# A change to a kernel

A Trainium2 kernel in raw Bass. Each change is traced through the code before it is run; then its result is given, and at the end why.

## The inputs

From the reference program:

~~~python
kernel_name = 'mk_macaron_d1_jaxref_r2_6da5e8'
~~~

The reference program's inputs, by name, type and shape:

~~~text
L0_attn_x: float32 [8, 1024, 512]
L0_attn_Wq: float32 [512, 512]
L0_attn_bq: float32 [512]
L0_attn_Wk: float32 [512, 512]
L0_attn_bk: float32 [512]
L0_attn_Wv: float32 [512, 512]
L0_attn_bv: float32 [512]
L0_attn_Wo: float32 [512, 512]
L0_attn_bo: float32 [512]
L0_ffn_w_router: float32 [512, 32]
L0_ffn_w_gate: float32 [32, 512, 512]
L0_ffn_w_up: float32 [32, 512, 512]
L0_ffn_w_down: float32 [32, 512, 512]
~~~

## The kernel

This version passes the check below. Parts that the changes do not touch are left out, as marked.

~~~python
import concourse.bass as bass
from concourse import mybir
from contextlib import ExitStack
F32 = mybir.dt.float32
F32R = mybir.dt.float32r
BF16 = mybir.dt.bfloat16
I32 = mybir.dt.int32
U32 = mybir.dt.uint32
ALU = mybir.AluOpType
ACT = mybir.ActivationFunctionType
AX = mybir.AxisListType
P = 128
B, L, D = 8, 1024, 512
T = B * L
NH, HD = 16, 32
# ... lines 16 to 27 left out
def past(count):
    return max(count, 0) if isinstance(count, int) else count
# ... lines 30 to 46 left out
    def pair(i, more=True):
        body(i, 0, (i, 1), (i + 1, 0) if more else None)
        body(i, 1, (i + 1, 0) if more else None, (i + 1, 1) if more else None)
# ... lines 50 to 53 left out
def rounds_deep(eng, n, body):
    def pair(i, left=2):
        rs = [(i + k // 2, k % 2) if k // 2 <= left else None for k in range(6)]
        body(i, 0, rs[0:5])
        body(i, 1, rs[1:6])
# ... lines 59 to 78 left out
        self.sem, self.steps = sem, steps
# ... lines 80 to 90 left out
    def sb(self, name, shape, dt=F32):
# ... lines 92 to 96 left out
    def sem(self, name):
        self.sems.append(self.ctx.enter_context(self.nc.semaphore(f"{self.name}_{name}")))
        return self.sems[-1]
    def pair(self, make, name, *a):
        return [make(f"{name}_{i}", *a) for i in range(2)]
# ... lines 102 to 118 left out
def route(nc, name, moved, x_in, wr, cst, base_out, table, attn=None):
    S = Space(nc, name)
    sb, ps, sem = S.sb, S.ps, S.sem
    NX = 4
    NA = 3
    with S.ctx:
        ident = sb("ident", [P, P])
# ... lines 126 to 159 left out
        seen = sb("seen", [P, E])
# ... lines 161 to 166 left out
        s_memset = sem("s_memset")
# ... lines 168 to 215 left out
        def _(sp):
            def load(r):
                sp.wait_ge(s_xn, past(TJ * (r - NX + 1)))
                sp.wait_ge(s_base, past(TJ * (r - NX + 1)))
                sp.dma_start(x[r % NX][:, :, :], x_ap(x_in, r)).then_inc(s_x[r % NX], 16)
            def load_ao(r):
                sp.wait_ge(s_op, past(TJ * (r - NA + 1)))
# ... lines 223 to 233 left out
            sp.dma_start(ident[:, :], cst["ident"]).then_inc(s_const, 16)
# ... lines 235 to 241 left out
            sp.wait_ge(s_memset, 5)
# ... lines 243 to 259 left out
        def _(pool):
            nc.gpsimd.memset(ones[:, :], 1.0).then_inc(s_memset, 1)
            nc.gpsimd.memset(unset[:, :, 0:1], T).then_inc(s_memset, 1)
            nc.gpsimd.memset(unset[:, :, 1:META], 0).then_inc(s_memset, 1)
            nc.gpsimd.memset(eps[:, :], EPS).then_inc(s_memset, 1)
            nc.gpsimd.memset(run[:, :], 0.0).then_inc(s_memset, 1)
            pool.wait_ge(s_unset, 16)
            for r in range(NG):
                par = r % 2
                pool.wait_ge(s_slots, r + 1)
                for j in range(TJ):
                    nc.gpsimd.indirect_dma_start(
                        out=table[0:NOSLOT, :], out_offset=bass.IndirectOffsetOnAxis(ap=slot_i[par][:, j:j + 1], axis=0),
# ... lines 273 to 277 left out
        def _(act):
            act.wait_ge(s_memset, 5)
# ... lines 280 to 282 left out
            def copies(r, js):
                for j in js:
                    n = TJ * r + j
                    act.wait_ge(s_tp, n + 1)
                    act.wait_ge(s_logits, past(n - 1))
                    nc.scalar.activation(xnT[j % 2][:, :, :], tp[j % 2][:, :, :], ACT.Copy).then_inc(s_xnT, 1)
# ... lines 289 to 316 left out
        def _(dve):
            dve.wait_ge(s_memset, 5)
# ... lines 319 to 330 left out
            def measure(r, js):
# ... lines 332 to 335 left out
                for j in js:
# ... lines 337 to 342 left out
                    dve.wait_ge(s_mv, past(n - 1))
# ... lines 344 to 348 left out
            def normalise(r):
# ... lines 350 to 355 left out
                dve.wait_ge(s_tp, past(TJ * r - TJ))
# ... lines 357 to 360 left out
                dve.wait_ge(s_base, past(TJ * (r - 1)))
# ... lines 362 to 384 left out
            def gates(r):
                dve.wait_ge(s_exp, r + 1)
                pick.link(nc.vector.tensor_reduce(out=den[:, :], in_=ex[:, :, :], axis=AX.X, op=ALU.add))
                pick.link(nc.vector.reciprocal(gate[:, :], den[:, :]))
                dve.wait_ge(s_onehot, r + 1)
                pick.link(nc.vector.tensor_reduce(out=seen[:, :], in_=onehot[:, :, :].rearrange("p j e -> p e j"),
                                                  axis=AX.X, op=ALU.add))
            def slots(r):
# ... lines 393 to 398 left out
                place.link(nc.vector.tensor_reduce(out=pos[:, :], in_=picked[:, :, :], axis=AX.X, op=ALU.add))
# ... lines 400 to 445 left out
        def _(pe):
            if attn:
                pe.wait_ge(s_wo, 2)
            def project(r, j):
                n = TJ * r + j
                pe.wait_ge(s_ao[r % NA], 16 * 2 * (r // NA + 1))
                pe.wait_ge(s_x2, past(n - TJ + 1))
                for k in range(KD):
                    last = matmul3(nc, op[j][:, :], [a[:, k, j * P:(j + 1) * P] for a in ao[r % NA]],
                                   [w[:, k, :] for w in wo], k == 0, k == KD - 1)
                last.then_inc(s_op, 1)
            def turn(r, j):
                n = TJ * r + j
                pe.wait_ge(s_xn, n + 1)
                pe.wait_ge(s_xnT, past(n - 1))
                for k in range(KD):
                    last = nc.tensor.transpose(tp[j % 2][:, k, :], xn[r % 2][:, j, k * P:(k + 1) * P], ident[:, :])
                last.then_inc(s_tp, 1)
            def products(r, j):
# ... lines 465 to 467 left out
                for k in range(KD):
                    last = nc.tensor.matmul(logits[:, j, :], xnT[j % 2][:, k, :], wr_sb[:, k, :],
                                            start=k == 0, stop=k == KD - 1)
                last.then_inc(s_logits, 1)
            def positions(r):
# ... lines 473 to 476 left out
                for j in range(TJ):
# ... lines 478 to 480 left out
                    last = nc.tensor.matmul(posp[:, j, :], ones[:, :], run[:, :], start=False, stop=True)
                last.then_inc(s_pos, 1)
# ... lines 483 to 487 left out
            pe.wait_ge(s_memset, 5)
# ... lines 489 to 503 left out
def experts(nc, name, moved, rows, table, wg, wu, wd, cst):
    S = Space(nc, name)
    sb, ps, sem = S.sb, S.ps, S.sem
    DEPTH = 4
    FULL = C // P
    REST = C - FULL * P
    HALF = D // 2
# ... lines 511 to 513 left out
    with S.ctx:
        ident = sb("ident", [P, P])
# ... lines 516 to 554 left out
        def ahead(i, b, k):
            return i + (b + k) // DEPTH, (b + k) % DEPTH
# ... lines 557 to 571 left out
        def _(sp):
            def load_raw(i, b, ws):
                e, par = number(i, b), b % 2
                for w in ws:
                    sp.wait_ge(s_hi, past(3 * (e - 2) + w + 1))
                    sp.wait_ge(s_lo, past(3 * (e - 2) + w + 1))
                    if w == 2:
                        sp.wait_ge(s_y, past(CT * (e - 1)))
# ... lines 580 to 588 left out
            def step(i, b, left):
                if left >= 2:
                    load_raw(*ahead(i, b, 2), range(3))
                if left >= 3:
                    load_meta(*ahead(i, b, 3))
            load_meta(0, 0)
            load_raw(0, 0, (0,))
            sp.dma_start(ident[:, :], cst["ident"]).then_inc(s_const, 16)
# ... lines 597 to 604 left out
        def _(pool):
# ... lines 606 to 608 left out
            def gather(i, b):
# ... lines 610 to 615 left out
                for c in range(FULL):
                    nc.gpsimd.indirect_dma_start(
                        out=piece(xg[b], c), out_offset=None, in_=rows,
                        in_offset=bass.IndirectOffsetOnAxis(ap=meta[b][:, c, 0:1], axis=0),
                        bounds_check=T - 1, oob_is_err=False).then_inc(s_xg[b], 16)
                pool.wait_ge(s_half, e + 1)
                nc.gpsimd.indirect_dma_start(
                    out=piece(xg[b], FULL), out_offset=None, in_=half_rows,
                    in_offset=bass.IndirectOffsetOnAxis(ap=half_i[b][:, 0:1], axis=0),
                    bounds_check=2 * T - 1, oob_is_err=False).then_inc(s_xg[b], 16)
            def scatter(i, b):
                e = number(i, b)
                pool.wait_ge(s_yc, CT * (e + 1))
                for c in range(FULL):
                    nc.gpsimd.indirect_dma_start(
                        out=rows, out_offset=bass.IndirectOffsetOnAxis(ap=meta[b][:, c, 0:1], axis=0),
                        in_=piece(xg[b], c), in_offset=None,
                        bounds_check=T - 1, oob_is_err=False).then_inc(s_out[b], 16)
                nc.gpsimd.indirect_dma_start(
                    out=half_rows, out_offset=bass.IndirectOffsetOnAxis(ap=half_i[b][:, 0:1], axis=0),
                    in_=piece(xg[b], FULL), in_offset=None,
                    bounds_check=2 * T - 1, oob_is_err=False).then_inc(s_out[b], 16)
            def step(i, b, left):
                if left >= 2:
                    gather(*ahead(i, b, 2))
# ... lines 641 to 646 left out
        def hi_weight(act, w, i, b):
            e, par = number(i, b), b % 2
            act.wait_ge(s_raw[w][par], 16 * (turns(i, b) + 1))
            act.wait_ge(s_gu, past(KF * (e - 1)))
            act.wait_ge(s_y, past(CT * (e - 1)))
            nc.scalar.activation(split[w][par][0][:, :, :], raw[w][par][:, :, :], ACT.Copy).then_inc(s_hi, 1)
# ... lines 653 to 658 left out
        def _(act):
            def hi_x(i, b, m):
# ... lines 661 to 663 left out
                nc.scalar.activation(chunks(xT[0], m, 0, FULL * P), turned(m, False), ACT.Copy).then_inc(s_xh, 1)
                nc.scalar.activation(chunks(xT[0], m, FULL * P, C), turned(m, True), ACT.Copy).then_inc(s_xh, 1)
            def step(i, b, left):
                e = number(i, b)
                nxt = ahead(i, b, 1)
                for f in range(KF):
                    n = KF * e + f
                    act.wait_ge(s_gu, n + 1)
                    act.wait_ge(s_af, past(n - 1))
                    nc.scalar.activation(sg[f % 2][:, :], gp[f % 2][:, :], ACT.Silu).then_inc(s_sg, 1)
                    if left and f < 2:
                        hi_weight(act, f, *nxt)
                if left:
# ... lines 677 to 686 left out
        def _(dve):
# ... lines 688 to 711 left out
            def step(i, b, left):
                e = number(i, b)
                nxt = ahead(i, b, 1)
                for f in range(KF):
                    n = KF * e + f
                    dve.wait_ge(s_sg, n + 1)
                    dve.wait_ge(s_al, past(n - 1))
# ... lines 719 to 726 left out
                    if left and f == 0:
                        lo_weight(dve, 0, *nxt)
                    if left and f == 1:
                        normalise(*nxt)
                    if left and f == 2:
                        lo_weight(dve, 1, *nxt)
                if left:
                    lo_x(*nxt, 0)
                add_y(i, b, 0)
                if left:
# ... lines 737 to 739 left out
                if left:
# ... lines 741 to 749 left out
        def _(pe):
            pe.wait_ge(s_const, 16)
            def turn(i, b, m):
# ... lines 753 to 755 left out
                for h in range(2):
                    k = KH * h + m
                    for c in range(FULL):
                        nc.tensor.transpose(tp[:, h, c * P:(c + 1) * P],
                                            xn[:, c * D + k * P:c * D + (k + 1) * P], ident[:, :])
                nc.tensor.transpose(tp[:, 0, FULL * P:(FULL + 1) * P],
                                    xn[:, FULL * D + m * P:FULL * D + (m + 1) * P], ident[:, :]).then_inc(s_tp, 1)
            def gate_up(i, b):
                e, par = number(i, b), b % 2
                for f in range(KF):
                    n = KF * e + f
                    pe.wait_ge(s_af, past(n - 1))
                    for w, out in ((0, gp), (1, up)):
                        if f == 0:
                            pe.wait_ge(s_lo, 3 * e + w + 1)
                        for m in range(KH):
                            if f == 0 and w == 0:
                                pe.wait_ge(s_xl, KD * e + 2 * m + 2)
                            for h in range(2):
                                k = KH * h + m
                                last = matmul3(nc, out[f % 2][:, :],
# ... lines 777 to 779 left out
                    last.then_inc(s_gu, 1)
            def down(i, b, c):
# ... lines 782 to 785 left out
                pe.wait_ge(s_yc, past(n - 1))
                for f in range(KF):
                    if c == 0:
                        pe.wait_ge(s_al, KF * e + f + 1)
                    last = matmul3(nc, yp[c % 2][:, :],
                                   [a[:, f, c * P:(c + 1) * P] for a in aT],
                                   [s[:, f, :] for s in split[2][par]], f == 0, f == KF - 1)
                last.then_inc(s_y, 1)
            def down_rest(i, b):
# ... lines 795 to 797 left out
                for f in range(KF):
                    for h in range(2):
                        last = nc.tensor.matmul(yp[FULL % 2][h * REST:(h + 1) * REST, 0:HALF],
                                                af[:, f, FULL * P:C], raw[2][par][:, f, h * HALF:(h + 1) * HALF],
                                                start=f == 0, stop=f == KF - 1)
                last.then_inc(s_y, 1)
            def step(i, b, left):
                nxt = ahead(i, b, 1)
                if left:
                    turn(*nxt, 0)
                down(i, b, 0)
                if left:
# ... lines 810 to 812 left out
                if left:
# ... lines 814 to 818 left out
def qkv(nc, name, x_in, wT, bias, cst, q_out, k_out, v_out):
    S = Space(nc, name)
    sb, ps, sem = S.sb, S.ps, S.sem
    NB = 4
    NQ = 2 * KD
    NU = NQ // 2
    HALF = HD // 2
    with S.ctx:
        ident = sb("ident", [P, P])
# ... lines 828 to 847 left out
        v = [sb(f"v{j}", [P, NH, HD]) for j in range(TJ)]
# ... lines 849 to 856 left out
        s_memset = sem("s_memset")
# ... lines 858 to 882 left out
        def _(sp):
            def load(i, par):
                sp.wait_ge(s_xa, past(TJ * (2 * i + par - 1)))
# ... lines 886 to 900 left out
            sp.dma_start(ident[:, :], cst["ident"]).then_inc(s_ident, 16)
# ... lines 902 to 926 left out
        def _(pool):
            nc.gpsimd.memset(eps[:, :], EPS).then_inc(s_memset, 1)
# ... lines 929 to 950 left out
        def _(act):
            act.wait_ge(s_memset, 1)
# ... lines 953 to 956 left out
            def hi_w(m):
                act.wait_ge(s_wraw[m], 16)
                nc.scalar.activation(w[m][0][:, :, :], wraw[m][:, :, :], ACT.Copy).then_inc(s_wh, 1)
            def hi_x(i, par, j):
                n = TJ * (2 * i + par) + j
                act.wait_ge(s_tp, n + 1)
                act.wait_ge(s_vp, past(TJ * (2 * i + par - 1)))
                nc.scalar.activation(xT[par][0][:, :, j * P:(j + 1) * P], tp[j % 2][:, :, :],
                                     ACT.Copy).then_inc(s_xh, 1)
            def hi_q(i, par, t):
# ... lines 967 to 970 left out
                nc.scalar.activation(qh[t % NB][:, :], q[:, :], ACT.Copy).then_inc(s_qh, 1)
# ... lines 972 to 988 left out
        def _(dve):
            dve.wait_ge(s_ident, 16)
            dve.wait_ge(s_memset, 1)
# ... lines 992 to 995 left out
            def measure(i, par, js):
                r = 2 * i + par
                dve.wait_ge(s_x[par], 16 * (i + 1))
                for j in js:
                    dve.wait_ge(s_mv, past(TJ * r + j - 1))
# ... lines 1001 to 1024 left out
            def multiply(i, par, t):
# ... lines 1026 to 1029 left out
                if t % 2 == 0:
                    dve.wait_ge(s_ql, past(n - 2))
# ... lines 1032 to 1058 left out
            measure(0, 0, (2, 3))
            normalise(0, 0)
            lo_w(ORDER[0])
            for j in range(TJ):
                lo_x(0, 0, j)
            for m in ORDER[1:]:
                lo_w(m)
            measure(0, 1, (0, 1))
            dve.wait_ge(s_const, 16 * N_CONST)
            rounds_ahead(dve, NG, step)
        @block.tensor
        def _(pe):
            pe.wait_ge(s_ident, 16)
            def turn(i, par, j):
                n = TJ * (2 * i + par) + j
                pe.wait_ge(s_xa, n + 1)
                pe.wait_ge(s_xl, past(n - 1))
                for k in range(KD):
                    last = nc.tensor.transpose(tp[j % 2][:, k, :], xa[:, j, k * P:(k + 1) * P], ident[:, :])
                last.then_inc(s_tp, 1)
            def project(i, par, t):
                n = NQ * (2 * i + par) + t
                pe.wait_ge(s_mul, past(2 * (n - NB + 1)))
                m, c = t // KD, t % KD
                if isinstance(n, int) and n in (0, KD):
                    pe.wait_ge(s_w, ORDER.index(m) + 1)
                for k in range(KD):
                    last = matmul3(nc, pp[t % NB][:, :], [s[:, k, c * P:(c + 1) * P] for s in w[m]],
                                   [s[:, k, :] for s in xT[par]], k == 0, k == KD - 1)
                last.then_inc(s_pp, 1)
            def values(i, par, j):
                n = TJ * (2 * i + par) + j
                pe.wait_ge(s_v, past(n - 1))
                if isinstance(n, int) and n == 0:
                    pe.wait_ge(s_w, ORDER.index(2) + 1)
                for k in range(KD):
                    last = matmul3(nc, vp[j % 2][:, :], [s[:, k, j * P:(j + 1) * P] for s in xT[par]],
                                   [s[:, k, :] for s in w[2]], k == 0, k == KD - 1)
                last.then_inc(s_vp, 1)
            def step(i, par, nxt, far):
                r = 2 * i + par
                pe.wait_ge(s_xl, TJ * (r + 1))
                for u in range(NU):
                    for t in (2 * u, 2 * u + 1):
                        project(i, par, t)
                        if nxt and t >= KD:
                            turn(*nxt, t - KD)
                    values(i, par, u)
            for j in range(TJ):
                turn(0, 0, j)
            rounds_ahead(pe, NG, step)
def attention(nc, name, q_in, k_in, v_in, cst, ao_out, sums, inverse):
    S = Space(nc, name)
    sb, ps, sem = S.sb, S.ps, S.sem
    NP = B * NH // 2
    KT = L // P
    HALF = L // 2
    SCALE = 1.0 / float(HD) ** 0.5
    CH = 4 * KT
    NM = CH + 1
    NG2 = KT // 2
    NB = 3
    DEPTH = 4
    RING = 8
    TURN = 3
    ROW = TURN + 2
    FIRST = KT - TURN
    NA, NZ = 10, 3
    ZT = 2 * L // P
    ADDED = (0, 2, 6, 8)
    JOINED = 4
    PLACE = (0, 1, 1, 2)
    READY = (6, 8, 10)
    TOTALS = {0: 0, 2: 1, 3: 2}
    with S.ctx:
        ident = sb("ident", [P, P])
        ones = sb("ones", [P, HD])
        qst = [sb(f"q{b}", [P, 2, L], F32R) for b in range(DEPTH)]
        kst = [sb(f"k{b}", [P, 2, L], F32R) for b in range(DEPTH)]
        v = [sb(f"v{b}", [P, KT, 2, HD]) for b in range(DEPTH)]
# ... lines 1139 to 1145 stand in the diff
        z = S.pair(sb, "z", [P, HALF])
        zt = S.pair(sb, "zt", [P, ZT])
        zi = S.pair(sb, "zi", [P, HALF])
        st = [ps(f"st{n}", [P, HALF]) for n in range(NB)]
        mx = [ps(f"mx{n}", [P, HALF]) for n in range(NB)]
        op = ps("op", [P, HALF])
        zp = ps("zp", [P, HALF])
        s_const = sem("s_const")
        s_memset = sem("s_memset")
        s_in = [sem(f"s_in{b}") for b in range(DEPTH)]
# ... lines 1156 to 1162 stand in the diff
        s_v = sem("s_v")
        s_z = sem("s_z")
        s_o = sem("s_o")
        s_zo = sem("s_zo")
        s_on = sem("s_on")
        s_oh = sem("s_oh")
        s_ol = sem("s_ol")
        s_o_stored = S.pair(sem, "s_o_stored")
        s_z_stored = sem("s_z_stored")
        s_zt = sem("s_zt")
        s_inv = sem("s_inv")
        s_inv_stored = sem("s_inv_stored")
        s_zi = sem("s_zi")
        block = S.block()
        N_OUT = 8
        N_IN = 3 + 3 + 1
        def tile(h, c):
            return slice((2 * h + c) * HD, (2 * h + c + 1) * HD)
        def prior(n):
            return n - NB if n >= NB else max(m for m in range(CH) if m % NB == n) - CH
        def half(c):
            return slice(c * HALF, (c + 1) * HALF)
        def ahead(i, b, k):
            return i + (b + k) // DEPTH, (b + k) % DEPTH
        @block.sync
        def _(sp):
            sp.dma_start(ident[:, :], cst["ident"]).then_inc(s_const, 16)
            def load(i, b):
                p = DEPTH * i + b
                sp.wait_ge(s_st, past(CH * (p - DEPTH + 1)))
                src = (bass.ds(p * (2 * HD), 2 * HD), slice(None))
                for blk, part in enumerate((0, 0, 1)):
                    sp.dma_start(qst[b][blk * HD:(blk + 1) * HD, :, :].bitcast(F32),
                                 q_in[part, src[0], :].rearrange("(h d) q -> d h q", h=2)).then_inc(s_in[b], 16)
                for blk, part in enumerate((0, 1, 0)):
                    sp.dma_start(kst[b][blk * HD:(blk + 1) * HD, :, :].bitcast(F32),
                                 k_in[part, src[0], :].rearrange("(h d) q -> d h q", h=2)).then_inc(s_in[b], 16)
                sp.wait_ge(s_v, past(KT * (p - DEPTH + 1)))
                sp.dma_start(v[b][:, :, :, :].rearrange("p t h c -> p t (h c)"), v_in[bass.ds(p, 1), :, :].rearrange(
                    "o (t p) c -> p (o t) c", p=P)).then_inc(s_in[b], 16)
            def pair_rows(ap, p):
                return ap[2 * p:2 * p + 2, :]
            def give_sums(p):
                sp.wait_ge(s_zo, p + 1)
                for h in range(2):
                    for c in range(2):
                        sp.dma_start(sums[2 * p + h:2 * p + h + 1, half(c)],
                                     z[p % 2][(2 * h + c) * HD:(2 * h + c) * HD + 1, :]).then_inc(s_z_stored, 16)
                sp.wait_ge(s_z_stored, 16 * 4 * (p + 1))
                sp.dma_start(zt[p % 2][:, :], pair_rows(sums, p).rearrange(
                    "h (b t) -> (h b) t", t=ZT)).then_inc(s_zt, 16)
            def take_inverse(p):
                sp.wait_ge(s_inv, p + 1)
                sp.dma_start(pair_rows(inverse, p).rearrange("h (b t) -> (h b) t", t=ZT),
                             zt[p % 2][:, :]).then_inc(s_inv_stored, 16)
                sp.wait_ge(s_inv_stored, 16 * (p + 1))
                sp.wait_ge(s_on, past(p - 1))
                for h in range(2):
                    for c in range(2):
                        sp.dma_start(zi[p % 2][tile(h, c), :], inverse[2 * p + h:2 * p + h + 1, half(c)].broadcast_to(
                            [HD, HALF])).then_inc(s_zi, 16)
            def store(p):
                sp.wait_ge(s_ol, p + 1)
                for part, src in enumerate((oh, ol)):
                    for h in range(2):
                        for c in range(2):
                            sp.dma_start(ao_out[part, p * (2 * HD) + h * HD:p * (2 * HD) + (h + 1) * HD, half(c)],
                                         src[p % 2][tile(h, c), :].bitcast(F32)).then_inc(s_o_stored[p % 2], 16)
            def step(i, b, left):
                p = DEPTH * i + b
                if p > 0:
                    give_sums(p - 1)
                if left >= 3:
                    load(*ahead(i, b, 3))
                if p > 0:
                    take_inverse(p - 1)
                if p > 1:
                    store(p - 2)
            for b in range(3):
                load(0, b)
            rounds_out(DEPTH, NP, step)
            give_sums(NP - 1)
            store(NP - 2)
            take_inverse(NP - 1)
            store(NP - 1)
            for par in range(2):
# ... lines 1249 to 1260 stand in the diff
                    pool.wait_ge(s_z, past(NZ * (p - 1) + g + 1))
                if g == 2:
                    pool.wait_ge(s_add, NA * p + JOINED + h + 1)
                if g == 3:
                    pool.wait_ge(s_z, NZ * p)
                nc.gpsimd.tensor_tensor(out=pairsum[h][PLACE[g]][:, :], in0=pr[h][2 * g % RING][:, :],
                                        in1=pr[h][(2 * g + 1) % RING][:, :], op=ALU.add).then_inc(s_add, 1)
            def join(p, h):
                pool.wait_ge(s_add, NA * p + ADDED[1] + h + 1)
                nc.gpsimd.tensor_tensor(out=pairsum[h][0][:, :], in0=pairsum[h][0][:, :],
                                        in1=pairsum[h][1][:, :], op=ALU.add).then_inc(s_add, 1)
            def scale(p):
                pool.wait_ge(s_o, p + 1)
                pool.wait_ge(s_zi, 16 * 4 * (p + 1))
                nc.gpsimd.tensor_tensor(out=o[p % 2][:, :], in0=o[p % 2][:, :], in1=zi[p % 2][:, :],
                                        op=ALU.mult).then_inc(s_on, 1)
            def rest(p):
                pool.wait_ge(s_oh, p + 1)
                nc.gpsimd.tensor_tensor(out=ol[p % 2][:, :], in0=o[p % 2][:, :], in1=oh[p % 2][:, :].bitcast(F32),
                                        op=ALU.subtract).then_inc(s_ol, 1)
            def step(i, b, left):
                p = DEPTH * i + b
                for g in range(NG2):
                    for h in range(2):
                        add(p, g, h)
                    if g == 0 and p > 1:
                        scale(p - 2)
                    if g == 1:
                        for h in range(2):
                            join(p, h)
                        if p > 1:
                            rest(p - 2)
            rounds_out(DEPTH, NP, step)
            for p in (NP - 2, NP - 1):
                scale(p)
                rest(p)
        @block.scalar
        def _(act):
            def exps(p, kt, x):
                h, c = x // 2, x % 2
                if c == 0:
                    act.wait_ge(s_v, past(KT * p + kt - RING + 1))
                    act.wait_ge(s_add, past(NA * (p if kt >= RING else p - 1) + ADDED[(kt - RING) // 2 % NG2] + h + 1))
# ... lines 1304 to 1313 stand in the diff
                nc.scalar.activation(o[p % 2][:, :], op[:, :], ACT.Copy).then_inc(s_o, 1)
            def copy_z(p):
                act.wait_ge(s_z, NZ * (p + 1))
                act.wait_ge(s_z_stored, past(16 * 4 * (p - 1)))
                nc.scalar.activation(z[p % 2][:, :], zp[:, :], ACT.Copy).then_inc(s_zo, 1)
            def hi_o(p):
                act.wait_ge(s_on, p + 1)
                act.wait_ge(s_o_stored[p % 2], 16 * N_OUT * (p // 2))
                nc.scalar.activation(oh[p % 2][:, :], o[p % 2][:, :], ACT.Copy).then_inc(s_oh, 1)
            def step(i, b, left):
                p = DEPTH * i + b
                for kt in range(KT):
                    for x in range(4):
                        exps(p, kt, x)
                        if p > 0 and (kt, x) == (0, 1):
                            copy_o(p - 1)
                        if p > 0 and (kt, x) == (3, 1):
# ... lines 1331 to 1340 stand in the diff
            for p in (NP - 2, NP - 1):
                hi_o(p)
# ... lines 1343 to 1349 stand in the diff
                    dve.wait_ge(s_max, NM * p)
                for h in range(2):
                    for c in range(2):
                        n = 4 * qt + 2 * h + c
                        dve.wait_ge(s_mx, CH * p + n + 1)
                        nc.vector.tensor_reduce(out=halves[:, h, qt, c:c + 1], in_=mx[n % NB][:, :], axis=AX.X,
                                                op=ALU.max).then_inc(s_max, 1)
            def join(i, b):
# ... lines 1358 to 1369 stand in the diff
            def step(i, b, left):
                p = DEPTH * i + b
                for qt in range(FIRST, KT):
                    if left:
                        maxima(*ahead(i, b, 1), qt)
                if left:
                    join(*ahead(i, b, 1))
                for qt in range(FIRST):
                    if left >= 2:
# ... lines 1379 to 1390 stand in the diff
            invert(NP - 1)
# ... lines 1392 to 1398 stand in the diff
                if n == 0:
                    pe.wait_ge(s_in[b], 16 * N_IN * (i + 1))
                pe.wait_ge(s_max, past(NM * p + prior(n) + (1 if n >= NB else 0)))
                nc.tensor.matmul(mx[n % NB][:, :], qst[b][0:3 * HD, h, qt * P:(qt + 1) * P],
                                 kst[b][0:3 * HD, h, half(c)], start=True, stop=True).then_inc(s_mx, 1)
            def row(i, b):
# ... lines 1405 to 1420 stand in the diff
            def products(p, b, kt):
                pe.wait_ge(s_exp, CH * p + 4 * kt + 4)
                if kt == 0:
                    pe.wait_ge(s_o, p)
                for h in range(2):
                    for c in range(2):
                        last = nc.tensor.matmul(op[tile(h, c), :], v[b][:, kt, h, :], pr[h][kt % RING][:, half(c)],
                                                start=kt == 0, stop=kt == KT - 1)
                last.then_inc(s_v, 1)
            def totals(p, g):
# ... lines 1431 to 1438 stand in the diff
                                                start=g == 0, stop=g == NZ - 1)
                last.then_inc(s_z, 1)
            def step(i, b, left):
                p = DEPTH * i + b
                nxt = ahead(i, b, 1)
                before = i + b > 0
                for kt in range(KT):
                    if kt in (2, 3) and before:
                        totals(p - 1, TOTALS[kt])
                    if kt == ROW and left:
                        row(*nxt)
                    if kt > 0:
                        products(p, b, kt - 1)
                    elif before:
                        products(p - 1, (b - 1) % DEPTH, KT - 1)
                    if kt == 0 and before:
                        totals(p - 1, TOTALS[kt])
                    for x in range(4):
                        if x == 0:
                            scores(p, b, kt, 3)
                        elif kt + 1 < KT:
                            scores(p, b, kt + 1, x - 1)
                        elif left:
                            scores(p + 1, nxt[1], 0, x - 1)
                        if kt < TURN and left:
                            rough(*nxt, 4 * (FIRST + kt) + x)
                        if kt >= TURN and left >= 2:
                            rough(*ahead(i, b, 2), 4 * (kt - TURN) + x)
            for n in range(CH):
                rough(0, 0, n)
            row(0, 0)
            for n in range(4 * FIRST):
                rough(0, 1, n)
            for x in range(3):
                scores(0, 0, 0, x)
            rounds_out(DEPTH, NP, step)
            products(NP - 1, DEPTH - 1, KT - 1)
            for g in range(NZ):
                totals(NP - 1, g)
def macaron(nc, x, wq, bq, wk, bk, wv, bv, wo, bo, w_router, w_gate, w_up, w_down,
            c_ident, c_tri, c_iota, c_tok, c_cos, c_sin, out):
    cst = {"ident": c_ident, "tri": c_tri, "iota": c_iota, "tok": c_tok, "cos": c_cos, "sin": c_sin}
    def dram(name, shape, dt=F32):
        return nc.dram_tensor(name, shape, dt, kind="Internal").ap()
    table = [dram(f"table{n}", [NOSLOT, META], I32) for n in range(2)]
    x1 = dram("x1", [T, D])
    q = dram("q", [2, B, D, L])
    k = dram("k", [2, B, D, L])
    v = dram("v", [B, NH // 2, L, 2 * HD])
    ao = dram("ao", [2, B, D, L])
    sums = dram("sums", [B * NH, L])
    inverse = dram("inverse", [B * NH, L])
    moved = {n: [nc.alloc_semaphore(name=f"{n}_moved_{k}") for k in range(many)]
             for n, many in (("r1", 2), ("e1", 8), ("r2", 2), ("e2", 8))}
    route(nc, "r1", moved["r1"], x, w_router, cst, x1, table[0])
    experts(nc, "e1", moved["e1"], x1, table[0], w_gate, w_up, w_down, cst)
    qkv(nc, "qkv", x1, (wq, wk, wv), (bq, bk, bv), cst, q, k, v)
    attention(nc, "att", q.rearrange("s b d q -> s (b d) q"), k.rearrange("s b d q -> s (b d) q"),
              v.rearrange("b g t c -> (b g) t c"), cst, ao.rearrange("s b d q -> s (b d) q"), sums, inverse)
    route(nc, "r2", moved["r2"], x1, w_router, cst, out, table[1], attn=(ao, wo, bo))
    experts(nc, "e2", moved["e2"], out, table[1], w_gate, w_up, w_down, cst)
def constants(np):
    inv = (np.float32(1.0) / np.float32(10000.0) ** (np.arange(0, HD, 2, dtype=np.float32) / np.float32(HD))).astype(np.float32)
    angle = np.arange(L, dtype=np.float32)[None, :] * np.tile(inv, 2 * P // HD)[:, None]
    t = np.arange(P)
    return {
        "c_ident": np.eye(P, dtype=np.float32),
        "c_tri": (t[:, None] <= t[None, :]).astype(np.float32),
        "c_iota": np.tile(np.arange(E, dtype=np.float32), (P, 1)),
        "c_tok": (t[:, None] + P * np.arange(TJ)[None, :]).astype(np.float32),
        "c_cos": np.cos(angle).astype(np.float32),
        "c_sin": np.sin(angle).astype(np.float32),
    }
def kernel(**inputs):
    import numpy as np
    import concourse.bacc as bacc
    from concourse.bass_utils import run_bass_kernel_spmd
    def w(name, turned=False):
        a = inputs[name]
        return np.ascontiguousarray(np.asarray(a).T if turned else np.asarray(a))
    def by_side(a):
        return a.reshape(-1, KD // 2, 2 * P // HD, 2, HD // 2).transpose(0, 1, 3, 2, 4).reshape(-1, D)
# ... lines 1521 to 1541 left out
~~~

## The check

Each version is built for the chip and then run in the instruction-level simulator with its race detector on. The run must end, and the outputs must be finite and agree with the reference within bounds. A version can fail by a data race, a semaphore race, a deadlock, NaN or inf, wrong values, a read of memory that it has not written, or a refusal by the build. The simulator fills memory that was never written with NaN and refuses most reads of bytes that still belong to an earlier tile.

## Change 1, to the kernel above

~~~diff
--- before.py
+++ after.py
@@ -1139,7 +1139,8 @@
         pr = [[sb(f"p{h}_{t}", [P, L]) for t in range(RING)] for h in range(2)]
         pairsum = [[sb(f"pairsum{h}_{t}", [P, L]) for t in range(NZ)] for h in range(2)]
         halves = sb("halves", [P, 2, KT, 2])
-        big = S.pair(sb, "big", [P, 2, KT, HD])
+        big = S.pair(sb, "big", [P, 2, KT])
+        rowst = S.pair(sb, "rowst", [2 * KT, P], F32R)
         o = S.pair(sb, "o", [P, HALF])
         oh = S.pair(sb, "oh", [P, HALF], F32R)
         ol = S.pair(sb, "ol", [P, HALF], F32R)
@@ -1156,7 +1157,8 @@
         s_mx = sem("s_mx")
         s_max = sem("s_max")
         s_row = sem("s_row")
-        s_rowq = [sem(f"s_rowq{h}") for h in range(2)]
+        s_rowc = sem("s_rowc")
+        s_rowq = sem("s_rowq")
         s_st = sem("s_st")
         s_exp = sem("s_exp")
         s_add = sem("s_add")
@@ -1249,12 +1251,12 @@
                 sp.wait_ge(s_o_stored[par], 16 * N_OUT * (NP // 2))
         @block.gpsimd
         def _(pool):
-            for par in range(2):
-                nc.gpsimd.memset(big[par][:, :, :, :], 0.0).then_inc(s_memset, 1)
             nc.gpsimd.memset(ones[:, :], 1.0).then_inc(s_memset, 1)
-            pool.wait_ge(s_memset, 3)
             for b in range(DEPTH):
+                pool.wait_ge(s_memset, 1 + 2 * b)
                 nc.gpsimd.memset(kst[b][3 * HD:4 * HD, :, :].bitcast(F32), -1.0).then_inc(s_memset, 1)
+                pool.wait_ge(s_memset, 2 + 2 * b)
+                nc.gpsimd.memset(qst[b][3 * HD:4 * HD, :, :].bitcast(F32), 0.0).then_inc(s_memset, 1)
             def add(p, g, h):
                 pool.wait_ge(s_exp, CH * p + 4 * (2 * g + 1) + 2 * h + 2)
                 if g < 2:
@@ -1304,10 +1306,15 @@
                 act.wait_ge(s_st, CH * p + 4 * kt + x + 1)
                 nc.scalar.activation(pr[h][kt % RING][:, half(c)], st[(4 * kt + x) % NB][:, :], ACT.Exp,
                                      scale=SCALE).then_inc(s_exp, 1)
-            def copy_row(i, b, c):
-                act.wait_ge(s_row, DEPTH * i + b + 1)
-                nc.scalar.activation(qst[b][3 * HD:4 * HD, 1, half(c)], zp[tile(1, c), :],
-                                     ACT.Copy).then_inc(s_rowq[1], 1)
+            def copy_row(i, b):
+                p = DEPTH * i + b
+                act.wait_ge(s_row, p + 1)
+                act.wait_ge(s_rowq, past(16 * (p - 1)))
+                nc.scalar.activation(rowst[p % 2][:, :], zp[0:2 * KT, 0:P], ACT.Copy).then_inc(s_rowc, 1)
+                act.wait_ge(s_rowc, p + 1)
+                act.wait_ge(s_memset, 1 + 2 * DEPTH)
+                nc.scalar.dma_start(qst[b][3 * HD:3 * HD + 1, :, :].bitcast(F32),
+                                    rowst[p % 2][:, :].bitcast(F32)).then_inc(s_rowq, 16)
             def copy_o(p):
                 act.wait_ge(s_v, KT * (p + 1))
                 act.wait_ge(s_ol, past(p - 1))
@@ -1331,10 +1338,9 @@
                             copy_z(p - 1)
                         if p > 1 and (kt, x) == (4, 3):
                             hi_o(p - 2)
-                        if left and kt in (ROW, ROW + 1) and x == 1:
-                            copy_row(*ahead(i, b, 1), kt - ROW)
-            for c in range(2):
-                copy_row(0, 0, c)
+                        if left and (kt, x) == (ROW, 1):
+                            copy_row(*ahead(i, b, 1))
+            copy_row(0, 0)
             rounds_out(DEPTH, NP, step)
             copy_o(NP - 1)
             copy_z(NP - 1)
@@ -1343,7 +1349,7 @@
         @block.vector
         def _(dve):
             dve.wait_ge(s_const, 16)
-            dve.wait_ge(s_memset, 3 + DEPTH)
+            dve.wait_ge(s_memset, 1 + 2 * DEPTH)
             def maxima(i, b, qt):
                 p = DEPTH * i + b
                 if qt == 0:
@@ -1358,12 +1364,8 @@
                 p = DEPTH * i + b
                 dve.wait_ge(s_max, NM * (p + 1) - 1)
                 dve.wait_ge(s_row, past(p - 1))
-                nc.vector.tensor_reduce(out=big[b % 2][:, :, :, 0], in_=halves[:, :, :, :], axis=AX.X,
+                nc.vector.tensor_reduce(out=big[b % 2][:, :, :], in_=halves[:, :, :, :], axis=AX.X,
                                         op=ALU.max).then_inc(s_max, 1)
-            def copy_row(i, b):
-                dve.wait_ge(s_row, DEPTH * i + b + 1)
-                for c in range(2):
-                    nc.vector.tensor_copy(qst[b][3 * HD:4 * HD, 0, half(c)], zp[tile(0, c), :]).then_inc(s_rowq[0], 1)
             def invert(p):
                 dve.wait_ge(s_zt, 16 * (p + 1))
                 nc.vector.reciprocal(zt[p % 2][:, :], zt[p % 2][:, :]).then_inc(s_inv, 1)
@@ -1379,12 +1381,9 @@
                         maxima(*ahead(i, b, 2), qt)
                     if p > 0 and qt == FIRST - 2:
                         invert(p - 1)
-                    if left and qt == ROW - TURN - 1:
-                        copy_row(*ahead(i, b, 1))
             for qt in range(KT):
                 maxima(0, 0, qt)
             join(0, 0)
-            copy_row(0, 0)
             for qt in range(FIRST):
                 maxima(0, 1, qt)
             rounds_out(DEPTH, NP, step)
@@ -1392,7 +1391,7 @@
         @block.tensor
         def _(pe):
             pe.wait_ge(s_const, 16)
-            pe.wait_ge(s_memset, 3 + DEPTH)
+            pe.wait_ge(s_memset, 1 + 2 * DEPTH)
             def rough(i, b, n):
                 p = DEPTH * i + b
                 qt, h, c = n // 4, n // 2 % 2, n % 2
@@ -1405,16 +1404,12 @@
                 p = DEPTH * i + b
                 pe.wait_ge(s_max, NM * (p + 1))
                 pe.wait_ge(s_zo, past(p - 1))
-                for t in range(KT // 2):
-                    for h in range(2):
-                        for c in range(2):
-                            last = nc.tensor.matmul(zp[tile(h, c), t * P:(t + 1) * P], big[b % 2][:, h, c * (KT // 2) + t, :],
-                                                    ident[:, :], start=True, stop=True)
-                last.then_inc(s_row, 1)
+                nc.tensor.matmul(zp[0:2 * KT, 0:P], big[b % 2][:, :, :].rearrange("p h t -> p (h t)"), ident[:, :],
+                                 start=True, stop=True).then_inc(s_row, 1)
             def scores(p, b, kt, x):
                 h, c = x // 2, x % 2
                 if kt == 0:
-                    pe.wait_ge(s_rowq[h], 2 * p + c + 1)
+                    pe.wait_ge(s_rowq, 16 * (p + 1))
                 pe.wait_ge(s_exp, past(CH * p + prior(4 * kt + x) + 1))
                 nc.tensor.matmul(st[(4 * kt + x) % NB][:, :], kst[b][:, h, kt * P:(kt + 1) * P],
                                  qst[b][:, h, c * HALF:(c + 1) * HALF], start=True, stop=True).then_inc(s_st, 1)
@@ -1431,8 +1426,7 @@
                 pe.wait_ge(s_add, NA * p + READY[g])
                 if g == 0:
                     pe.wait_ge(s_zo, p)
-                    for h in range(2):
-                        pe.wait_ge(s_rowq[h], 2 * min(p + 2, NP))
+                    pe.wait_ge(s_rowc, min(p + 2, NP))
                 for h in range(2):
                     for c in range(2):
                         last = nc.tensor.matmul(zp[tile(h, c), :], ones[:, :], pairsum[h][g][:, half(c)],
~~~

### Trace

1. Hunks in order.
- Buffers: `big` shrinks from [P, 2, KT, HD] to [P, 2, KT]; `rowst` pair [16, 128] F32R is new.
- Semaphores: `s_rowq[0..1]` become one `s_rowq`; `s_rowc` is new.
- Pool: the `big` memsets go, and `qst[b][96:128]` is set to 0 beside the `kst` memset, in a waited chain.
- Scalar: `copy_row` now copies `zp[0:16, 0:128]` to `rowst[p % 2]`, then a DMA goes to `qst[b][96:97]`. It is called once, at (ROW, 1), and once in the prologue.
- Vector: `join` writes the smaller `big`, the vector `copy_row` and its two calls go, and the memset wait changes.
- Tensor: the memset wait changes; `row` is one matmul; `scores` waits on `s_rowq`; `totals` waits on `s_rowc`.

2. Memset chain, DEPTH = 4. `ones` gives 1. For b=0, `wait_ge(s_memset, 1)`, kst gives 2, wait 2, qst gives 3. For b=1, waits of 3 and 4 lead to 5. For b=3, waits of 7 and 8 lead to 9. Vector, tensor and scalar wait for `1 + 2 * DEPTH` = 9, so the count is reached exactly. Nothing printed still waits for 3 + DEPTH. The removed `big` memsets had no other purpose than the 31 zero columns, and `big` is now wholly written by `join`: out [128,2,8] from [128,2,8,2] reduced over X.

3. Does the transpose put the values in the right place? `row` takes lhsT `big` as [128, 16] and `ident` [128, 128], giving `zp[h*8+t, q] = big[q, h, t]`. M is 16, N is 128, fp32, inside one bank. `rowst` has the same layout. Read in order, source element (h*8+t, q) has flat number h*1024 + t*128 + q. The destination [1, 2, 1024] at (0, h, t*128+q) has the same flat number. The old code put `big[q, h, c*4+t]` at column c*512+t*128+q of head h, which is the same position. The order is right.

4. Do the contents of the 32 extra rows still sum to minus the maximum? `kst` rows 96 to 127 are -1. Formerly the matmul left row 96 as the maximum and 97 to 127 as zero. Now row 96 comes from the DMA and 97 to 127 from the pool memset of 0.0. `scores` reads `qst[b][:, h, ...]`, all 128 rows. Loads write only `blk * HD` for blk 0 to 2, rows 0 to 95, so the zeros survive every reload. Tensor waited for 9, so the zeros are written before the first read.

5. Is the DMA legal? Both sides are viewed as F32, so there is no cast, which the Trainium skill's DMA page would bind to GpSimd. It is issued from scalar, a hardware path. The destination is one partition with contiguous rows, the source 16 partitions through dim 0; neither steps partitions in a later dim. The shapes differ, [1,2,1024] against [16,128], with 2048 elements each. The same page chooses the engine count from a divisor of both sides' slowest dims and reports copies with the sides' dims split differently, so hardware takes it. Whether the builder insists on equal shapes is not shown; this stays as a residual risk.

6. DMA read after the scalar write. `rowst` is written with `.then_inc(s_rowc, 1)`, then `act.wait_ge(s_rowc, p + 1)` stands before `nc.scalar.dma_start`. Issue order alone is not relied on. For p=0 the wait is 1; for p=5 it is 6. Closed. Writing `rowst[p % 2]` again needs DMA p-2 to have read it: `s_rowq >= 16 * (p - 1)` covers DMAs 0 to p-2. At p=2 that is 16, DMA 0.

7. One semaphore for successive DMAs: can increments of DMA p+1 fill a wait meant for DMA p? The DMA page warns of exactly that for two in flight. `copy_row(p+1)` stands in scalar step p after `exps(p, 5, 1)`, which waits for `s_st >= CH*p + 22`. That score comes after `scores(p, b, 0, 0)`, which waited for `s_rowq >= 16 * (p + 1)`. So DMA p has fully landed before DMA p+1 is issued. For p=0: `scores(0,0,0,0)` waits for 16, and DMA 1 follows a wait of `s_st` 22. For the last, DMA NP-1 is issued in step NP-2 and `scores(NP-1, ...)` waits for 16*NP. No ambiguity remains.

8. Overwriting `qst[b]` row 96 at pair p while scores of p-4 still read it? Scalar has already passed `s_st` waits into pair p-1, which exceed CH*(p-3), all scores of p-4. `rough` reads only `0:3 * HD`, so it never touches row 96. The memset of zeros is ordered before the DMA by the scalar wait for 9.

9. The `zp` bank. `row(p)` waits for `s_zo >= p-1`: `copy_z(p-2)` has read the totals last put there. An earlier row's scalar read is closed by `s_rowq` in the preceding scores, which follows `s_rowc`. `totals(p, 0)` runs in step p+1 at kt=0, after `row(p+1)` of step p at kt=5, and waits for `s_rowc >= min(p+2, NP)`: the copy of row p+1 is done. At the end, NP suffices. Totals g=1 and 2 come at kt=2 and 3, before the row at kt=5, so `start=True` of `row` does not clear bits of an open group. Vector no longer reads the bank.

10. Progress. Prologue: tensor roughs 32 tiles, vector reduces and joins (`s_max` 33), `row(0,0)` raises `s_row` to 1, scalar copies, the DMA gives 16, and `scores(0,0,0,x)` goes on. Middle step p: `row(p+1)` needs `s_max = 33*(p+2)`, from roughs at kt 0 to 2 and `join`, and `s_zo >= p` from `copy_z(p-1)` at scalar (3,1), earlier than (5,1). Scalar at (5,1) needs `scores(p,5,1)`, issued at kt=4, x=2. The next pair's first score is issued at kt=7, x=1, and its DMA depends on nothing after that. No cycle. Removing the vector `copy_row` only drops waits.

11. Did removed vector waits protect `big` or `halves`? `join(p)` keeps `s_row >= p-1`, so `row(p-2)` has read the same `big` slot. `maxima` at qt=0 keeps `s_max >= NM * p`, after the previous join. Both hold.

12. Precision: scalar writes F32R into `rowst`, as it formerly wrote into F32R `qst`; the DMA moves bits. The same shift enters both numerator and sum. SBUF use falls: two `big` of 2048 bytes become 64, and two `rowst` add 512 each.

13. The riskiest new access is the DMA into `qst[b]` row 96, read by `scores`; `pe.wait_ge(s_rowq, 16 * (p + 1))` closes it, with step 7 excluding mixed counts. The unequal shapes of that DMA are the one open point, a build refusal if they are not accepted. The forecast is that the version passes.

Verdict before the run: it passes the check (chance of passing: 83 in 100).

### Result

The version passed the check. It also gave the right result on a Trainium2 chip.

## Why change 1 passed

A near version failed with a data race:

~~~text
RaceCondition: Serialization hazard (Pool instruction with Q7 core 6 writing SBUF partitions 96-111 then Pool instruction with Q7 core 0 writing SBUF partitions 96-111): the earlier instruction is Pool instruction #558 and engine Pool is only synchronized with Pool instructions through #557 when the current instruction issues; two Q7 cores both reading, or both writing, the same 16 SBUF partitions at the same time can corrupt data and hang the Pool engine (seen on trn2 hardware). Make the Pool engine wait for the earlier instruction's completion before it issues the current one.
Earlier instruction:
[cut]
~~~

From that version to this one:

~~~diff
--- before.py
+++ after.py
@@ -1254,5 +1254,7 @@
             nc.gpsimd.memset(ones[:, :], 1.0).then_inc(s_memset, 1)
             for b in range(DEPTH):
+                pool.wait_ge(s_memset, 1 + 2 * b)
                 nc.gpsimd.memset(kst[b][3 * HD:4 * HD, :, :].bitcast(F32), -1.0).then_inc(s_memset, 1)
+                pool.wait_ge(s_memset, 2 + 2 * b)
                 nc.gpsimd.memset(qst[b][3 * HD:4 * HD, :, :].bitcast(F32), 0.0).then_inc(s_memset, 1)
             def add(p, g, h):
~~~

The easiest place to break was the Pool memset chain. `ones[:, :]` starts at partition 0 and spans 128 partitions, so core 6 writes partitions 96-111. The `kst` and `qst` memsets start at partition `3 * HD` = 96, where, with cores counted from the operand's start, core 0 writes 96-111. The message names that pair: core 6, then core 0, both writing 96-111, with Pool synchronized only through the instruction before. The rule comes from the message: Pool must wait for the earlier instruction's completion before it issues the current one. The GPSIMD page agrees that consecutive Pool instructions are no barrier between cores.

The near version lacks both waits. The blamed pair is likely `ones` followed by the first `kst` memset, since the message as cut names no tensors. Here `pool.wait_ge(s_memset, 1 + 2 * b)` at b = 0 waits for 1, the completion of `ones`. The second added wait and the later turns of the first separate memsets that all start at 96; whether they are needed is not run.

The other new path, the DMA into row 96 of `qst[b]`, is held by the wait on `s_rowc` before it and by `pe.wait_ge(s_rowq, 16 * (p + 1))` before its reader.

The trace in hindsight. Step 13 decided for a pass from the row-96 DMA. Step 2 counted the chain rightly (1, 3, 5, up to 9) but never asked why Pool waits on itself, so the core 6 against core 0 hazard went unseen. No count or order in the trace is false. Step 5 misreads the DMA page: the copies "with the sides' dims split differently" reported there are DRAM-to-DRAM runs that timed out on too many descriptors, so they do not support "so hardware takes it". The result settles the doubt of steps 5 and 13: the build accepts a DMA of [16, 128] into [1, 2, 1024], and the chip gave the right result.

To carry over. When Pool instructions with different start partitions write overlapping partitions back to back, map each operand's Q7 cores from its own start and check that Pool waits for the earlier one's completion.
